# A change to a kernel

A Trainium2 kernel in raw Bass. Each change is traced through the code before it is run; then its result is given, and at the end why.

## The inputs

From the reference program:

~~~python
kernel_name = 'mk_conv_attn_hybrid_d2_conv_nchw512_r2_44bffa'
~~~

The reference program's inputs, by name, type and shape:

~~~text
x: float32 [4, 256, 32, 32]
L0_conv_wq: float32 [32, 256]
L0_conv_wk: float32 [32, 256]
L0_conv_wv: float32 [256, 256]
L0_conv_gamma: float32 [1]
L1_attn_gn_scale: float32 [256]
L1_attn_gn_bias: float32 [256]
L1_attn_w_qkv: float32 [256, 768]
L1_attn_b_qkv: float32 [768]
L1_attn_w_proj: float32 [256, 256]
L1_attn_b_proj: float32 [256]
L1_ffn_Wr: float32 [256, 8]
L1_ffn_br: float32 [8]
L1_ffn_W1: float32 [8, 256, 1024]
L1_ffn_b1: float32 [8, 1024]
L1_ffn_W2: float32 [8, 1024, 256]
L1_ffn_b2: float32 [8, 256]
~~~

## The kernel

This version passes the check below. Parts that the changes do not touch are left out, as marked.

~~~python
from contextlib import ExitStack
import numpy as np
import concourse.bass as bass
from concourse import mybir
F32 = mybir.dt.float32
F32R = mybir.dt.float32r
I32 = mybir.dt.int32
ALU = mybir.AluOpType
ACT = mybir.ActivationFunctionType
AX = mybir.AxisListType
P = 128
B, C, N = 4, 256, 1024
CT = C // P
NB = N // P
HALF = 512
D = 32
NH = C // D
HG = P // D
GROUPS = 32
E, H = 8, 1024
KC = H // P
# ... lines 22 to 24 left out
STACK = 3 * D
ROWS = STACK + 2
LN_EPS, GN_EPS = 1e-5, 1e-5
SCALE = float(1.0 / np.sqrt(D))
RSQRT_SEED = float(0x5F3759DF)
class Steps:
    def __init__(self, eng, sem, base=0):
        self.eng, self.sem, self.base, self.n = eng, sem, base, 0
    def did(self, ins):
        self.n += 1
        ins.then_inc(self.sem, 1)
    def wait(self):
        self.eng.wait_ge(self.sem, self.base + self.n)
def raw(ap):
    return ap.bitcast(F32)
# ... lines 40 to 53 left out
class Phase:
    def __init__(self, nc, ctx, tag):
        self.nc, self.ctx, self.tag = nc, ctx, tag
    def sb(self, name, shape, dt=F32):
        return self.ctx.enter_context(self.nc.sbuf_tensor(self.tag + name, shape, dt))
    def ps(self, name, shape):
        return self.ctx.enter_context(self.nc.psum_tensor(self.tag + name, shape, F32))
    def sems(self, *names):
        got = [self.ctx.enter_context(self.nc.semaphore(self.tag + n)) for n in names]
        return got if len(got) > 1 else got[0]
def over_blocks(row, n):
    return row.rearrange("p (o c) -> p o c", o=1).to_broadcast([P, n, row.shape[-1]])
# ... lines 66 to 70 left out
        last = nc.vector.tensor_scalar(lnt[:, j, :], res[:, j, :], mv[:, j, 0:1], rstd[:, j:j + 1],
                                       ALU.subtract, ALU.mult)
# ... lines 73 to 78 left out
def turn(nc, dst, blocks, ident):
    for j in range(NB):
        last = nc.tensor.transpose(dst[:, j // 4, j % 4 * P:(j % 4 + 1) * P], blocks(j), ident[:, :])
# ... lines 82 to 89 left out
SLOTS = HG
LEAD = NB + NB // 2
EARLY = 2
STACK_DMAS = 5
class Heads:
    def __init__(self, nc, ctx, memory):
        self.nc, self.memory, sems = nc, memory, Phase(nc, ctx, "s_")
        self.stk, self.vh = [], []
        self.slots(range(EARLY))
# ... lines 99 to 102 left out
        self.maxrow_in = [sems.sems(f"maxrow_in{s}") for s in range(SLOTS)]
        self.pe_max, self.pe_maxt, self.a_mrow = sems.sems("pe_max", "pe_maxt", "a_mrow")
        self.v_max, self.v_mh, self.v_split = sems.sems("v_max", "v_mh", "v_split")
    def sb(self, name, shape, dt=F32):
        return self.memory.enter_context(self.nc.sbuf_tensor("s_" + name, shape, dt, side="right"))
    def slots(self, which):
        for s in which:
            self.stk.append([self.sb(f"stk{s}{k}", [ROWS, N], F32R) for k in "nm"])
            self.vh.append(self.sb(f"vh{s}", [P, NB, D]))
    def loaded(self, sem_of, per, t, j):
        return sem_of[j % SLOTS], (t + j // SLOTS + 1) * per
    def load(self, sp, io, t, j):
        h, s = SLOTS * t + j, j % SLOTS
        q, k = (io["qk_scr"][i, bass.ds(h, 1)].rearrange("o s d n -> (o s d) n") for i in range(2))
        for dst, src in ((self.stk[s][0][0:2 * D, :], q), (self.stk[s][0][2 * D:STACK, :], q[0:D, :]),
                         (self.stk[s][1][0:D, :], k[0:D, :]), (self.stk[s][1][D:STACK, :], k)):
            sp.dma_start(raw(dst), src).then_inc(self.stack_in[s], 16)
        sp.dma_start(self.vh[s][:, :, :],
                     io["v_scr"][bass.ds(h, 1)].rearrange("o p (j d) -> p (o j) d", d=D)).then_inc(self.stack_in[s], 16)
    def maxima(self, pe, ps_m, g, s, nb, first=False):
        n_st, m_st = self.stk[s]
        for half in range(2):
            if not first:
                pe.wait_ge(self.v_max, 2 * g + half - 1)
            self.nc.tensor.matmul(ps_m[:, half, :], n_st[0:STACK, nb * P:(nb + 1) * P],
                                  m_st[0:STACK, half * HALF:(half + 1) * HALF], start=True, stop=True).then_inc(self.pe_max, 1)
    def block_max(self, dve, ps_m, g, k, nb):
        for half in range(2):
            dve.wait_ge(self.pe_max, 2 * g + half + 1)
            self.nc.vector.tensor_reduce(self.nmax[k][:, nb, half:half + 1], ps_m[:, half, :], AX.X, ALU.max,
                                         negate=True).then_inc(self.v_max, 1)
    def split_max(self, dve, t, j, first=False):
        h, nm, msplit = SLOTS * t + j, self.nmax[j % 2], self.msplit
        dve.wait_ge(self.v_max, 2 * NB * (h + 1))
# ... lines 137 to 142 left out
        self.nc.vector.tensor_tensor(msplit[:, NB:2 * NB], self.nmaxes[:, :], raw(msplit[:, 0:NB]),
                                     ALU.subtract).then_inc(self.v_split, 1)
    def max_turn(self, pe, dst, ident, t, j):
        pe.wait_ge(self.v_split, SLOTS * t + j + 1)
        self.nc.tensor.transpose(dst[0:2 * NB, 0:P], raw(self.msplit[:, :]), ident[:, :]).then_inc(self.pe_maxt, 1)
    def next_rows(self, act, src, t, j, first=False):
        act.wait_ge(self.pe_maxt, SLOTS * t + j + 1)
        if not first:
            act.wait_ge(*self.loaded(self.maxrow_in, 32, t, j - 1))
        self.nc.scalar.activation(self.mrow[:, :], src[0:2 * NB, 0:P], ACT.Copy).then_inc(self.a_mrow, 1)
    def max_rows(self, sp, t, j):
        sp.wait_ge(self.a_mrow, SLOTS * t + j + 1)
# ... lines 155 to 165 stand in the diff
        b_v1, b_pr, gamma = sb("b_v1", [P, C]), sb("b_pr", [P, C]), sb("gamma", [P, 1])
        x_c, x_t = sb("x_c", [P, CT, N]), [sb(f"x_t{k}", [P, NB, C]) for k in range(2)]
        res, lnt = [sb(f"res{k}", [P, NB, C]) for k in range(2)], sb("lnt", [P, NB, C])
        h_c, vhead = sb("h_c", [P, CT, N]), sb("vhead", [P, NH, NB, D])
        val = [sb(f"val{k}", [P, NB, C + 1]) for k in range(2)]
        stk = [[sb(f"stk{k}{x}", [ROWS, N], F32R) for x in "nm"] for k in range(2)]
        expd = sb("expd", [P, NB, N])
        hi0, lo0 = sb("conv_hi", [2 * D, N], F32R), sb("conv_lo", [2 * D, N], F32R)
# ... lines 174 to 185 left out
        ps_v = ps("ps_v", [P, 2, HALF])
        turned_max, sums = ps_v[0:2 * NB, 0, 0:P], ps_m[:, 0, 0:CT]
        first_in, consts_in, xc_in, stack_in, maxrow_in = sem("first_in", "consts_in", "xc_in", "stack_in", "maxrow_in")
        xt_in = [sem(f"xt_in{k}") for k in range(2)]
        spilled, v_stored = sem("spilled", "v_stored")
        r_stored = [sem(f"r_stored{k}") for k in range(2)]
        pe_qk0, pe_v0, pe_max, pe_maxt = sem("pe_qk0", "pe_v0", "pe_max", "pe_maxt")
        pe_exp, pe_pv0, pe_lnt, pe_gn, pe_qk1, pe_v1 = sem("pe_exp", "pe_pv0", "pe_lnt", "pe_gn", "pe_qk1", "pe_v1")
        a_hi0, a_v0, a_mrow, a_exp, a_h, a_hi = sem("a_hi0", "a_v0", "a_mrow", "a_exp", "a_h", "a_hi")
        v_set, v_step, v_mh, v_lo0, v_max, v_split = sem("v_set", "v_step", "v_mh", "v_lo0", "v_max", "v_split")
# ... lines 196 to 202 stand in the diff
            (w_qk1[:, :, :, :], io["w_qk1"].rearrange("(t p) g m -> p t g m", p=P)),
            (w_v1[:, :, :], io["w_v1"].rearrange("(t p) m -> p t m", p=P)),
            (b_qk1[:, :], io["b_qk1"]), (gnw[:, :, :], io["gnw"]),
            (b_v1[:, :], io["b_v1"].partition_broadcast(P)),
            (b_pr[:, :], io["b_pr"].partition_broadcast(P)),
# ... lines 208 to 210 left out
        with nc.Block() as block:
            @block.sync
            def _(sp):
                def image_in(b):
                    sp.dma_start(x_c[:, :, :], io["x_c"][b].rearrange("(t p) n -> p t n", p=P)).then_inc(xc_in, 16)
                def stacks(b):
# ... lines 217 to 219 left out
                    n_st, m_st = stk[b % 2]
                    q_hi, q_lo, k_hi, k_lo = hi0[0:D, :], lo0[0:D, :], hi0[D:2 * D, :], lo0[D:2 * D, :]
                    for st, parts in ((n_st, (k_hi, k_lo, k_hi)), (m_st, (q_hi, q_hi, q_lo))):
                        for r, part in enumerate(parts):
                            sp.dma_start(raw(st[r * D:(r + 1) * D, :]), raw(part)).then_inc(stack_in, 16)
                def max_rows(b):
                    sp.wait_ge(a_mrow, b + 1)
                    for part in range(2):
                        sp.dma_start(raw(stk[b % 2][0][STACK + part:STACK + part + 1, :]),
                                     raw(mrow[part * NB:(part + 1) * NB, :])).then_inc(maxrow_in, 16)
                def next_image(b):
                    if b < B:
                        sp.wait_ge(pe_v0, PIECES * b)
                        image_in(b)
# ... lines 234 to 239 stand in the diff
                    sp.wait_ge(v_v1, 2 * b + 2)
                    sp.dma_start(io["v_scr"][b * NH:(b + 1) * NH].rearrange("h p x -> p h x"),
                                 vhead[:, :, :, :].rearrange("p h j d -> p h (j d)")).then_inc(v_stored, 16)
                sp.dma_start(w_qk0[:, :, :], io["w_qk0"].rearrange("(t p) m -> p t m", p=P)).then_inc(first_in, 16)
                image_in(0)
                sp.dma_start(w_v0[:, :, :], io["w_v0"].rearrange("(t p) m -> p t m", p=P)).then_inc(first_in, 16)
                for dst, src in consts:
                    sp.dma_start(dst, src).then_inc(consts_in, 16)
                stacks(0)
                next_image(1)
                max_rows(0)
# ... lines 251 to 271 stand in the diff
                sp.wait_ge(spilled, 16 * 8 * B)
            @block.gpsimd
            def _(pool):
                def image_in(b):
                    pool.dma_start(x_t[b % 2][:, :, :], io["x_t"][b].rearrange("(j p) c -> p j c", p=P)).then_inc(xt_in[b % 2], 16)
# ... lines 277 to 279 left out
                for b in range(B):
# ... lines 281 to 287 left out
                    if b + 2 < B:
                        pool.wait_ge(v_res0, NB * b + NB)
                        image_in(b + 2)
            @block.scalar
            def _(act):
                def project(b):
# ... lines 294 to 296 left out
                    nc.scalar.activation(hi0[:, :], flat(ps_m[0:2 * D]), ACT.Copy).then_inc(a_hi0, 1)
                def values_piece(b, n):
# ... lines 299 to 301 left out
                    nc.scalar.activation(val[b % 2][:, 2 * n:2 * n + 2, 0:C],
                                         ps_v[:, n % 2, :].rearrange("p (j c) -> p j c", c=C), ACT.Copy).then_inc(a_v0, 1)
                def max_rows(b):
                    act.wait_ge(pe_maxt, b + 1)
                    if b:
                        act.wait_ge(maxrow_in, 32 * b)
                    nc.scalar.activation(mrow[:, :], turned_max, ACT.Copy).then_inc(a_mrow, 1)
# ... lines 309 to 316 left out
                def heads_in(b):
                    act.wait_ge(v_gab, b + 1)
                    if b:
                        act.wait_ge(pe_v1, 2 * b)
                    for t in range(CT):
# ... lines 322 to 327 stand in the diff
                        nc.scalar.activation(hi[it][:, :], flat(ps_e[it % 2]), ACT.Identity,
                                             bias=b_qk1[:, it:it + 1]).then_inc(a_hi, 1)
                act.wait_ge(consts_in, all_consts)
                project(0)
                for n in range(PIECES):
                    values_piece(0, n)
                for b in range(-1, B):
                    if b >= 1:
                        heads_in(b - 1)
                    if b + 1 < B:
                        max_rows(b + 1)
                        if b + 2 < B:
# ... lines 340 to 346 stand in the diff
                    pe.wait_ge(xc_in, 16 * b + 16)
                    if b:
                        pe.wait_ge(v_max, NB * b)
                    for half in range(2):
                        for t in range(CT):
                            last = nc.tensor.matmul(ps_m[0:2 * D, half, :], w_qk0[:, t, :],
                                                    x_c[:, t, half * HALF:(half + 1) * HALF], start=(t == 0), stop=(t == CT - 1))
                    last.then_inc(pe_qk0, 1)
                def values_piece(b, n):
                    if b and n < 2:
                        pe.wait_ge(a_v0, PIECES * b)
                        pe.wait_ge(a_mrow, b)
                        if b >= 2:
                            pe.wait_ge(v_res0, NB * (b - 1))
                    if n >= 2:
                        pe.wait_ge(a_v0, PIECES * b + n - 1)
                    for j in range(2):
                        for t in range(CT):
                            last = nc.tensor.matmul(ps_v[:, n % 2, j * C:(j + 1) * C],
# ... lines 366 to 368 left out
                def maxima(b, nb):
                    n_st, m_st = stk[b % 2]
                    if nb == 0:
                        pe.wait_ge(stack_in, 96 * b + 96)
                    if b + nb:
                        pe.wait_ge(v_max, b * NB + nb)
                    for half in range(2):
                        last = nc.tensor.matmul(ps_m[:, half, :], n_st[0:STACK, nb * P:(nb + 1) * P],
                                                m_st[0:STACK, half * HALF:(half + 1) * HALF], start=True, stop=True)
                    last.then_inc(pe_max, 1)
                def max_turn(b):
                    pe.wait_ge(v_split, b + 1)
                    if b == 0:
                        pe.wait_ge(a_v0, PIECES)
                    else:
                        pe.wait_ge(v_res0, NB * b - 1)
                    nc.tensor.transpose(turned_max, raw(msplit[:, :]), ident[:, :]).then_inc(pe_maxt, 1)
                def scores(b, m):
                    n_st, m_st = stk[b % 2]
                    if m == 0:
                        pe.wait_ge(maxrow_in, 32 * b + 32)
# ... lines 390 to 399 left out
                def outputs(b, j):
# ... lines 401 to 403 left out
                    if j >= 2:
                        pe.wait_ge(v_res0, NB * b + j - 1)
                    elif b == B - 1:
                        pe.wait_ge(v_res0, NB * b + j - 1)
                    for m in range(NB):
                        last = nc.tensor.matmul(ps_v[:, j % 2, 0:C + 1], expd[:, m, j * P:(j + 1) * P],
                                                val[b % 2][:, m, :], start=(m == 0), stop=(m == NB - 1))
                    last.then_inc(pe_pv0, 1)
                def norms(b, part):
                    if part == 0:
                        pe.wait_ge(v_ln, b + 1)
                        for t in range(CT):
                            turn(nc, ps_e[t], lambda j: lnt[:, j, t * P:(t + 1) * P], ident).then_inc(pe_lnt, 1)
                    else:
# ... lines 418 to 424 stand in the diff
                def heads_qk(b, it):
                    pe.wait_ge(a_h, 2 * b + 2)
                    if it >= 2:
                        pe.wait_ge(v_lo, 4 * b + it - 1)
                    for half in range(2):
                        for t in range(CT):
                            last = nc.tensor.matmul(ps_e[it % 2][:, half, :], w_qk1[:, t, it, :],
# ... lines 432 to 434 left out
                def heads_v(b, q):
                    pe.wait_ge(v_lo, 4 * b + 3 + q)
                    by_token(nc, ps_e[q], h_c, w_v1, q).then_inc(pe_v1, 1)
                precedes = {2: [(norms, 1)], 3: [(norms, 2)]}
                follows = {0: [(norms, 0)], 5: [(heads_qk, 0), (heads_qk, 1)], 6: [(heads_qk, 2), (heads_qk, 3)],
                           7: [(heads_v, 0), (heads_v, 1)]}
# ... lines 441 to 444 left out
                pe.wait_ge(v_set, 1)
# ... lines 446 to 448 left out
                for b in range(-1, B):
                    for j in range(NB if b >= 0 else 0):
                        outputs(b, j)
                        if b:
                            for part, n in precedes.get(j, ()):
                                part(b - 1, n)
                        if b + 1 < B:
                            maxima(b + 1, j)
                        if b:
                            for part, n in follows.get(j, ()):
                                part(b - 1, n)
                    if b + 1 < B:
                        max_turn(b + 1)
                        if b + 2 < B:
                            project(b + 2)
                        for m in range(NB):
# ... lines 465 to 482 stand in the diff
                    nc.vector.memset(raw(hd.stk[s][1][STACK:ROWS, :]), 1.0)
                for k in range(2):
                    nc.vector.memset(raw(stk[k][1][STACK:ROWS, :]), 1.0)
                    last = nc.vector.memset(val[k][:, :, C:C + 1], 1.0)
                last.then_inc(v_set, 1)
                st = Steps(dve, v_step)
                def project(b):
                    dve.wait_ge(a_hi0, b + 1)
                    nc.vector.tensor_tensor(lo0[:, :], flat(ps_m[0:2 * D]), raw(hi0[:, :]), ALU.subtract).then_inc(v_lo0, 1)
                def block_max(b, nb):
                    dve.wait_ge(pe_max, b * NB + nb + 1)
                    nc.vector.tensor_reduce(nmax[b % 2][:, nb:nb + 1], ps_m[:, :, :], AX.XY, ALU.max, negate=True).then_inc(v_max, 1)
                def split_max(b):
                    dve.wait_ge(v_max, b * NB + NB)
# ... lines 497 to 500 left out
                    nc.vector.tensor_tensor(msplit[:, NB:2 * NB], nmax[b % 2][:, :], raw(msplit[:, 0:NB]), ALU.subtract).then_inc(v_split, 1)
                def residual(b, j):
# ... lines 503 to 507 left out
                    st.did(nc.vector.reciprocal(rc[:, :], ps_v[:, j % 2, C:C + 1]))
# ... lines 509 to 511 left out
                    nc.vector.scalar_tensor_tensor(res[b % 2][:, j, :], ps_v[:, j % 2, 0:C], rg[:, :], x_t[b % 2][:, j, :],
                                                   ALU.mult, ALU.add).then_inc(v_res0, 1)
                    dve.wait_ge(v_res0, NB * b + j + 1)
# ... lines 515 to 521 left out
                def norms(b, part):
                    if part == 0:
# ... lines 524 to 532 left out
                    elif part == 1:
# ... lines 534 to 551 left out
                def heads_qk(b, it):
                    dve.wait_ge(a_hi, 4 * b + it + 1)
                    nc.vector.scalar_tensor_tensor(lo[it][:, :], flat(ps_e[it % 2]), b_qk1[:, it:it + 1],
                                                   raw(hi[it][:, :]), ALU.add, ALU.subtract).then_inc(v_lo, 1)
                def heads_v(b, q):
# ... lines 557 to 559 left out
                    nc.vector.tensor_tensor(vhead[:, :, 4 * q:4 * q + 4, :].rearrange("p h j d -> p j h d"),
                                            flat(ps_e[q]).rearrange("p (j h d) -> p j h d", h=NH, d=D),
                                            b_v1[:, :].rearrange("p (o h d) -> p o h d", o=1, d=D).to_broadcast([P, 4, NH, D]),
                                            ALU.add).then_inc(v_v1, 1)
                precedes = {2: [(norms, 1)], 3: [(norms, 2)]}
                follows = {0: [(norms, 0)], 5: [(heads_qk, 0), (heads_qk, 1)], 6: [(heads_qk, 2), (heads_qk, 3)],
                           7: [(heads_v, 0), (heads_v, 1)]}
# ... lines 567 to 572 left out
                for b in range(B):
                    for j in range(NB):
                        if b:
                            for part, n in precedes.get(j, ()):
                                part(b - 1, n)
                        if b + 1 < B:
                            block_max(b + 1, j)
                            if j == NB - 1:
                                split_max(b + 1)
                        residual(b, j)
                        if b:
                            for part, n in follows.get(j, ()):
                                part(b - 1, n)
# ... lines 586 to 596 stand in the diff
def head_phase(nc, io, keep, sems, hd):
    with ExitStack() as ctx:
        ph = Phase(nc, ctx, "h_")
        sb, ps, sem = ph.sb, ph.ps, ph.sems
# ... lines 601 to 607 stand in the diff
        osum = sb("osum", [P, HALF])
        outh = [sb(f"outh{k}", [P, NB, D]) for k in range(2)]
        padding = keep["padding"]
        rc8 = [sb(f"rc8{k}", [P, 2, 4]) for k in range(2)]
        ps_m = ps("ps_m", [P, 2, HALF])
        ps_e = [ps(f"ps_e{k}", [P, 2, HALF]) for k in range(2)]
        ps_o = [ps(f"ps_o{k}", [P, HALF]) for k in range(2)]
        stack_in, maxrow_in = hd.stack_in, hd.maxrow_in
# ... lines 616 to 623 stand in the diff
        def stream(eng, head):
            head(0, 0, first=True)
            with eng.Fori(0, HEADS // SLOTS - 1) as t:
                for j in range(1, SLOTS + 1):
                    head(t, j)
            for j in range(1, SLOTS):
                head(HEADS // SLOTS - 1, j, left=SLOTS - 1 - j)
# ... lines 631 to 638 stand in the diff
                    sp.dma_start(io["o_scr"][bass.ds(t + j // HG, 1), :, :, j % HG * D:(j % HG + 1) * D].rearrange("o p j d -> p (o j) d"),
                                 outh[j % 2][:, :, :]).then_inc(out_stored[j % 2], 16)
                def head(t, j, first=False, left=SLOTS):
                    h = SLOTS * t + j
                    if not first:
                        if left >= SLOTS - 1:
                            sp.wait_ge(pe_exp, NB * h)
                            sp.wait_ge(pe_pv, NB * h)
                            hd.load(sp, io, t, j + SLOTS - 1)
                        store(t, j - 1)
                    if left >= 1:
                        hd.max_rows(sp, t, j + 1)
                for j in range(EARLY, SLOTS):
                    hd.load(sp, io, 0, j)
                stream(sp, head)
                for dst, src in consts:
                    sp.dma_start(dst, src).then_inc(sems["consts_in"], 16)
                vals_load(sp, io, keep, sems, 0)
                res_load(sp, io, keep, sems, 0)
                store(HEADS // SLOTS - 1, SLOTS - 1)
                for k in range(2):
# ... lines 660 to 665 stand in the diff
                pool.wait_ge(pad_in, 16)
                pool.dma_start(io["t_scr"][B * N:B * N + P, :], padding[:, 0:C]).then_inc(sems["zeroed"], 16)
                for e in range(E):
                    pool.wait_ge(pe_exp, NB * (3 * e + 2))
                    pool.dma_start(keep["w1"][:, e], io["w1"][e].rearrange("(t p) m -> p t m", p=P)).then_inc(sems["w_in"], 16)
                    pool.dma_start(keep["w2"][:, e], io["w2"][e].rearrange("(k p) m -> p k m", p=P)).then_inc(sems["w_in"], 16)
            @block.scalar
            def _(act):
# ... lines 674 to 678 left out
                def head(t, j, first=False, left=SLOTS):
                    h = SLOTS * t + j
                    for m in range(NB):
# ... lines 682 to 685 left out
                        if m == 1 and not first:
                            outputs(t, j - 1)
                        if m == 4 and left >= 1:
                            hd.next_rows(act, ps_o[(j + 1) % 2], t, j + 1)
                stream(act, head)
# ... lines 691 to 699 stand in the diff
                    for half in range(2):
                        last = nc.tensor.matmul(ps_e[m % 2][:, half, :], m_st[:, m * P:(m + 1) * P],
                                                n_st[:, half * HALF:(half + 1) * HALF], start=True, stop=True)
                    last.then_inc(pe_exp, 1)
                def outputs(t, j):
                    pe.wait_ge(a_o, SLOTS * t + j + 1)
                    for q in range(4):
                        last = nc.tensor.transpose(ps_o[j % 2][:, q * P:(q + 1) * P], osum[:, q * P:(q + 1) * P], ident[:, :])
                    last.then_inc(pe_ot, 1)
                def values(s, k, m):
                    for half in range(2):
                        for kind, w in enumerate((vh[s][:, m, :], ones[:, :])):
                            c = (2 * half + kind) * D
                            mm = nc.tensor.matmul(ps_o[k][c:c + D, :], w, expd[:, m % RING, half * HALF:(half + 1) * HALF],
                                                  start=(m == 0), stop=(m == NB - 1))
                    mm.then_inc(pe_pv, 1)
                def head(t, j, first=False, left=SLOTS):
                    h = SLOTS * t + j
                    for i in range(NB):
                        if i == 0:
                            pe.wait_ge(*hd.loaded(maxrow_in, 32, t, j))
                        if not (first and i < 2):
                            pe.wait_ge(a_exp, NB * h + i - 1)
                        scores(j % SLOTS, i)
# ... lines 724 to 731 stand in the diff
                        if i == 3 and not first:
                            outputs(t, j - 1)
                        if i == 4 and left >= 1:
                            if not first:
                                pe.wait_ge(v_norm, h)
                            hd.max_turn(pe, ps_o[(j + 1) % 2], ident, t, j + 1)
                stream(pe, head)
                for m in range(NB - LAG, NB):
                    pe.wait_ge(a_exp, NB * (HEADS - 1) + m + 1)
                    values(SLOTS - 1, 1, m)
# ... lines 742 to 750 stand in the diff
                    turned = ps_o[j % 2][:, :].rearrange("p (t a k d) -> p a t k d", t=4, a=2, k=2)
                    nc.vector.reciprocal(rc8[j % 2][:, :, :], turned[:, :, :, 1, 0]).then_inc(v_rc, 1)
                    dve.wait_ge(v_rc, h + 1)
                    dve.wait_ge(out_stored[j % 2], 16 * (SLOTS // 2 * t + j // 2 + 1))
                    nc.vector.tensor_tensor(outh[j % 2][:, :, :].rearrange("p (a t) d -> p a t d", a=2),
                                            turned[:, :, :, 0, :],
                                            rc8[j % 2][:, :, :].rearrange("p a (t o) -> p a t o", o=1).to_broadcast([P, 2, 4, D]),
                                            ALU.mult).then_inc(v_norm, 1)
                def head(t, j, first=False, left=SLOTS):
                    h = SLOTS * t + j
                    for i in range(NB):
                        ahead = 1 if i < NB // 2 else 2
                        if left >= ahead:
                            hd.block_max(dve, ps_m, NB * h + LEAD + i, (j + ahead) % 2, (i + NB // 2) % NB)
                        if i == 3:
                            if left >= 1:
                                hd.split_max(dve, t, j + 1)
# ... lines 768 to 779 left out
def output_phase(nc, io, keep, sems):
    with ExitStack() as ctx:
        ph = Phase(nc, ctx, "c_")
        sb, ps, sem = ph.sb, ph.ps, ph.sems
        ident, b_rt, w_pr, w_rt, vals_t, lnt = (keep[n] for n in ("ident", "b_rt", "w_pr", "w_rt", "vals_t", "lnt"))
        token_id = sb("token_id", [P, TB], I32)
        before, allones = sb("before", [P, P]), sb("allones", [P, P])
# ... lines 787 to 796 left out
        ps_v = [ps(f"ps_v{k}", [P, 2, HALF]) for k in range(2)]
# ... lines 798 to 800 left out
        t_stored, ids_in, g_ids, region_in = sem("t_stored", "ids_in", "g_ids", "region_in")
        v_onehot, pe_count = sem("v_onehot", "pe_count")
        consts_in, vals_in, res_in = sems["consts_in"], sems["vals_in"], [sems[f"res_in{k}"] for k in range(2)]
        pe_vt, pe_pr, pe_l2t, pe_rt = sem("pe_vt", "pe_pr", "pe_l2t", "pe_rt")
        a_vt, a_l2t = sem("a_vt", "a_l2t")
        v_step, v_res1, v_l2, v_rt = sem("v_step", "v_res1", "v_l2", "v_rt")
        all_consts = 16 * 3
        with nc.Block() as block:
            @block.sync
            def _(sp):
                res_load(sp, io, keep, sems, 1)
                sp.dma_start(token_id[:, :], io["token_id"]).then_inc(ids_in, 16)
                for dst, name in ((before[:, :], "before"), (allones[:, :], "allones"), (expert_rev[:, :], "expert_rev"),
# ... lines 814 to 832 left out
            def _(act):
                def outputs(b):
                    for t in range(CT):
# ... lines 836 to 838 left out
                        nc.scalar.activation(vals_c[:, t, :], flat(ps_v[t]), ACT.Copy).then_inc(a_vt, 1)
# ... lines 840 to 853 left out
            def _(pe):
                pe.wait_ge(consts_in, all_consts)
                def turn_vals(b):
# ... lines 857 to 859 left out
                    for t in range(CT):
                        turn(nc, ps_v[t], lambda j: vals_t[:, t, j, :], ident).then_inc(pe_vt, 1)
                def project(b):
                    pe.wait_ge(a_vt, CT * b + CT)
                    for q in range(2):
                        by_token(nc, ps_v[q], vals_c, w_pr, q).then_inc(pe_pr, 1)
                def route(b):
# ... lines 867 to 869 left out
                    for half in range(2):
                        n = 2 * b + half
                        for t in range(CT):
                            if n:
                                pe.wait_ge(a_l2t, 2 * n + t - 1)
                            for j in range(4):
                                last = nc.tensor.transpose(ps_l[t][:, j * P:(j + 1) * P],
                                                           lnt[:, b * NB + 4 * half + j, t * P:(t + 1) * P], ident[:, :])
# ... lines 878 to 885 left out
                def count(b):
                    oh = onehot[:, :, :].rearrange("p t e -> p (t e)")
                    pe.wait_ge(v_onehot, b + 1)
                    for n, w in enumerate((before, allones)):
# ... lines 890 to 905 left out
            def _(dve):
# ... lines 907 to 913 left out
                def residual(b):
                    r = res[b % 2]
                    for q in range(2):
                        dve.wait_ge(pe_pr, 2 * b + q + 1)
                        dve.wait_ge(res_in[b % 2], 16 * (b // 2 + 1))
                        nc.vector.tensor_tensor(r[:, 4 * q:4 * q + 4, :], flat(ps_v[q]).rearrange("p (j c) -> p j c", c=C),
# ... lines 920 to 955 left out
def expert_phase(nc, io, keep, sems):
    with ExitStack() as ctx:
        def sb(name, shape, dt=F32):
            return ctx.enter_context(nc.sbuf_tensor(name, shape, dt))
        def ps(name, shape):
            return ctx.enter_context(nc.psum_tensor(name, shape, F32))
        def sem(name):
            return ctx.enter_context(nc.semaphore(name))
        w1, w2, prior = keep["w1"], keep["w2"], keep["prior"]
        ident = keep["ident"]
        expert_no, region, row_no = sb("expert_no", [P, E]), sb("region", [P, E]), sb("row_no", [P, 1])
        steps128, tile_no = sb("steps128", [P, TB]), sb("tile_no", [P, TILES])
        bias = keep["res0"][:, :, :].rearrange("p j c -> p (j c)")[0:2 * E, 0:H + C]
        bias_hi = keep["vals_t"][:, :, :, :].rearrange("p t j c -> p (t j c)")[0:2 * E, 0:H + C].bitcast(F32R)
        bias_mask = sb("bias_mask", [2 * E, 1])
        expert_of = sb("expert_of", [P, 1])
        bias_st = sb("bias_st", [2 * E, H + C], F32R)
# ... lines 973 to 982 left out
        hid, hid_c = flat_vals[:, 0:H], flat_vals[:, H:2 * H].rearrange("p (k n) -> p k n", n=P)
# ... lines 984 to 988 left out
        consts_in, bias_in = sem("consts_in2"), sem("bias_in")
        scattered, xs_in, g_taken = sems["scattered"], sem("xs_in"), sem("g_taken")
        t_in, out_stored, g_ids = sem("t_in"), sem("out_stored"), sem("g_ids")
        g_pause = sem("g_pause")
        v_step, v_pad, v_start = sem("v_step2"), sem("v_pad"), sem("v_start")
        v_pick_all, v_bias = sem("v_pick_all"), sem("v_bias")
        v_xs, v_hid, v_ys = sem("v_xs"), sem("v_hid"), sem("v_ys")
        v_pick = [sem(f"v_pick{k}") for k in (1, 2)]
        pe_xs, pe_hid, pe_hidt, pe_ys = sem("pe_xs"), sem("pe_hid"), sem("pe_hidt"), sem("pe_ys")
        a_gelu = sem("a_gelu")
# ... lines 999 to 1001 left out
        with nc.Block() as block:
            @block.sync
            def _(sp):
                for dst, name in consts:
                    sp.dma_start(dst[:, :], io[name]).then_inc(consts_in, 16)
                for dup in range(2):
                    sp.dma_start(bias[dup * E:(dup + 1) * E, 0:H], io["b1"]).then_inc(bias_in, 16)
                    sp.dma_start(bias[dup * E:(dup + 1) * E, H:H + C], io["b2"]).then_inc(bias_in, 16)
# ... lines 1010 to 1021 left out
            def _(pool):
# ... lines 1023 to 1026 left out
                for e in range(E):
                    pool.indirect_dma_start(io["xs_scr"][:, :], bass.IndirectOffsetOnAxis(ap=pad_pos[:, e:e + 1], axis=0),
                                            keep["padding"][:, :], None).then_inc(scattered, 16)
# ... lines 1030 to 1036 left out
                def scatter():
                    pool.indirect_dma_start(io["out"][:, :], bass.IndirectOffsetOnAxis(ap=id_out[:, :], axis=0),
                                            ys[:, :], None).then_inc(out_stored, 16)
# ... lines 1040 to 1056 left out
                def done(i, last=False):
                    pool.wait_ge(out_stored, 16 * i + 16)
# ... lines 1059 to 1075 left out
            def _(dve):
# ... lines 1077 to 1114 left out
                nc.vector.scalar_tensor_tensor(bias_st[:, :], raw(bias_hi), bias_mask[:, :], bias,
# ... lines 1116 to 1121 left out
                def result(i, first=False):
                    dve.wait_ge(pe_ys, i + 1)
                    if not first:
                        dve.wait_ge(out_stored, 16 * i)
# ... lines 1126 to 1150 left out
            def _(pe):
# ... lines 1152 to 1155 left out
                def tokens(i):
                    pe.wait_ge(xs_in, 16 * i + 16)
                    for t in range(CT):
                        last = nc.tensor.transpose(ps_x[:, t * P:(t + 1) * P], xs[:, t * P:(t + 1) * P], ident[:, :])
                    last.then_inc(pe_xs, 1)
                def first_layer(i):
# ... lines 1162 to 1164 left out
                    for half in range(2):
                        cols = slice(half * HALF, (half + 1) * HALF)
                        nc.tensor.matmul(ps_h[:, half, :], pick[0][:, :], bias_st[:, cols], start=True, stop=False)
                        for t in range(CT):
                            last = nc.tensor.matmul(ps_h[:, half, :], xs_c[:, t, :],
                                                    w1[:, bass.ds(e, 1), t, cols].rearrange("p o n -> p (o n)"),
                                                    start=False, stop=(t == CT - 1))
                    last.then_inc(pe_hid, 1)
                def turn_hidden(i):
                    pe.wait_ge(a_gelu, i + 1)
                    for k in range(KC):
                        last = nc.tensor.transpose(ps_t[:, k // 4, k % 4 * P:(k % 4 + 1) * P], hid[:, k * P:(k + 1) * P], ident[:, :])
                    last.then_inc(pe_hidt, 1)
                def second_layer(i, first=False):
# ... lines 1179 to 1182 left out
                    nc.tensor.matmul(ps_y[:, 0:C], pick[1][:, :], bias_st[:, H:H + C], start=True, stop=False)
                    pe.wait_ge(v_hid, i + 1)
                    for k in range(KC):
                        last = nc.tensor.matmul(ps_y[:, 0:C], hid_c[:, k, :],
                                                w2[:, bass.ds(e, 1), k, :].rearrange("p o n -> p (o n)"),
                                                start=False, stop=(k == KC - 1))
# ... lines 1189 to 1212 left out
                with act.Fori(1, TILES) as i:
                    gelu(i)
def program(nc, io):
    for n, shape in (("qk_scr", [2, B * NH, 2, D, N]),
                     ("v_scr", [B * NH, P, NB * D]), ("o_scr", [B * CT, P, NB, P]),
# ... lines 1218 to 1230 stand in the diff
        during_heads.close()
        keep.update(kept((("lnt", [P, TB, C + 1]), ("prior", [P, TB + 1, E]))))
        keep["pos"] = ctx.enter_context(nc.sbuf_tensor("pos", [P, TB], I32))
        output_phase(nc, io, keep, sems)
        expert_phase(nc, io, keep, sems)
def kernel(**inputs):
# ... lines 1237 to 1241 left out
    get = lambda n: _np.asarray(inputs[n])
    wqkv = get("L1_attn_w_qkv").reshape(C, NH, 3, D)
    bqkv = get("L1_attn_b_qkv").reshape(NH, 3, D)
    part = _np.arange(P)
    f = _np.float32
    arrays = {
        "x_c": x, "x_t": x.transpose(0, 2, 1),
        "w_qk0": _np.concatenate([get("L0_conv_wq"), get("L0_conv_wk")]).T, "w_v0": get("L0_conv_wv").T,
        "gamma": get("L0_conv_gamma"),
        "w_qk1": wqkv[:, :, 0:2].reshape(C, 2, HG, 2, D).transpose(0, 1, 3, 2, 4).reshape(C, 4, P),
        "b_qk1": bqkv[:, 0:2].reshape(2, HG, 2, D).transpose(0, 2, 1, 3).reshape(4, P).T,
        "w_v1": wqkv[:, :, 2].reshape(C, C), "b_v1": bqkv[:, 2].reshape(C),
        "gnw": _np.stack([get("L1_attn_gn_scale").reshape(CT, P), get("L1_attn_gn_bias").reshape(CT, P)], -1).transpose(1, 0, 2),
        "w_pr": get("L1_attn_w_proj"), "b_pr": get("L1_attn_b_proj"),
        "w_rt": get("L1_ffn_Wr"), "b_rt": get("L1_ffn_br"),
        "w1": get("L1_ffn_W1"), "b1": get("L1_ffn_b1"), "w2": get("L1_ffn_W2"), "b2": get("L1_ffn_b2"),
        "ident": _np.eye(P, dtype=f),
        "gmat": (part[:, None] // (C // GROUPS) == part[None, :] // (C // GROUPS)).astype(f) / f(C // GROUPS),
        "before": (part[:, None] < part[None, :]).astype(f), "allones": _np.ones((P, P), f),
        "expert_rev": _np.tile(_np.arange(E, 0, -1, dtype=f), (P, 1)),
        "expert_no": _np.tile(_np.arange(E, dtype=f), (P, 1)), "region": _np.tile(_np.arange(E, dtype=f) * REGION, (P, 1)),
        "row_no": part.astype(f)[:, None],
        "expert_of": (part % E).astype(f)[:, None],
        "bias_mask": -(_np.arange(2 * E) >= E).astype(f)[:, None],
        "steps128": _np.tile(_np.arange(TB, dtype=f) * P, (P, 1)),
        "token_id": (part[:, None] + P * _np.arange(TB)[None, :]).astype(_np.int32),
        "pad_id": (B * N + part[:, None]).astype(_np.int32),
# ... lines 1269 to 1271 left out
    feed, io = {}, {}
    for name, a in arrays.items():
        a = _np.ascontiguousarray(a)
        feed[f"in_{name}"] = a
        io[name] = nc.dram_tensor(f"in_{name}", a.shape, _mybir.dt.from_np(a.dtype), kind="ExternalInput").ap()
# ... lines 1277 to 1281 left out
~~~

## The check

Each version is built for the chip and then run in the instruction-level simulator with its race detector on. The run must end, and the outputs must be finite and agree with the reference within bounds. A version can fail by a data race, a semaphore race, a deadlock, NaN or inf, wrong values, a read of memory that it has not written, or a refusal by the build. The simulator fills memory that was never written with NaN and refuses most reads of bytes that still belong to an earlier tile. The race detector takes semaphore waits and drains, with what follows from them, as order. Queue order serves between TensorE's matmuls and transposes, except in the row-tile case below; on another engine it does not order a compute instruction's write after an earlier compute instruction's read, whatever the distance. It also counts as data races, when nothing orders them, two engines on one PSUM bank and 32-partition quadrant, reads included; two matmuls from different row tiles of one tiling mode into one bank and quadrant; and two Pool instructions in which different Q7 cores both read or both write the same 16 partitions, the cores being counted from each operand's start partition. A wait on an engine's compute instruction covers its earlier compute instructions. Most reads of SBUF or PSUM bytes last written under another tensor's name are refused, padding included.

## Change 1, to the kernel above

~~~diff
--- before.py
+++ after.py
@@ -155,11 +155,11 @@
         for part in range(2):
             sp.dma_start(raw(self.stk[j % SLOTS][0][STACK + part:STACK + part + 1, :]),
                          raw(self.mrow[part * NB:(part + 1) * NB, :])).then_inc(self.maxrow_in[j % SLOTS], 16)
-def conv_phase(nc, io, hd):
+def conv_phase(nc, io, keep, hd):
     with ExitStack() as ctx:
         ph = Phase(nc, ctx, "a_")
         sb, ps, sem = ph.sb, ph.ps, ph.sems
-        ident, gmat = sb("ident", [P, P]), sb("gmat", [P, P])
+        ident, gmat = keep["ident"], sb("gmat", [P, P])
         w_qk0, w_v0 = sb("w_qk0", [P, CT, 2 * D]), sb("w_v0", [P, CT, C])
         w_qk1, w_v1 = sb("w_qk1", [P, CT, 4, P]), sb("w_v1", [P, CT, C])
         b_qk1, gnw = sb("b_qk1", [P, 4]), sb("gnw", [P, CT, 2])
@@ -196,7 +196,7 @@
         v_res0, v_ln, v_gst, v_gd1, v_gdev, v_gab = sem("v_res0", "v_ln", "v_gst", "v_gd1", "v_gdev", "v_gab")
         v_lo, v_v1, v_sums, g_res = sem("v_lo", "v_v1", "v_sums", "g_res")
         PIECES = 4
-        HEAD_BLOCKS = (2, 0, 2, 4, 0, 2, 2, 0)
+        HEAD_BLOCKS = (2, 2, 2, 1, 1, 1, 1, 1, 1)
         assert sum(HEAD_BLOCKS) == LEAD
         consts = [
             (ident[:, :], io["ident"]), (gmat[:, :], io["gmat"]),
@@ -234,6 +234,8 @@
                 def heads_out(b):
                     for it in range(4):
                         g, k = it // 2, it % 2
+                        if b == B - 1 and it == 3:
+                            hd.max_rows(sp, 0, 0)
                         sp.wait_ge(v_lo, 4 * b + it + 1)
                         for part, s in enumerate((hi, lo)):
                             sp.dma_start(io["qk_scr"][k, b * NH + g * HG:b * NH + (g + 1) * HG, part], raw(s[it][:, :])).then_inc(spilled, 16)
@@ -251,21 +253,19 @@
                 stacks(1)
                 next_image(2)
                 for b in range(B):
-                    if b:
-                        heads_out(b - 1)
-                    if b == 1:
+                    if b == 2:
                         sp.wait_ge(spilled, 128)
                         sp.wait_ge(v_stored, 16)
                         for j in range(EARLY):
                             hd.load(sp, io, 0, j)
+                    if b:
+                        heads_out(b - 1)
                     if b + 1 < B:
                         max_rows(b + 1)
                     if b + 2 < B:
                         stacks(b + 2)
                         next_image(b + 3)
                 heads_out(B - 1)
-                hd.max_rows(sp, 0, 0)
-                sp.wait_ge(hd.maxrow_in[0], 32)
                 for k in range(2):
                     sp.wait_ge(r_stored[k], 16 * B // 2)
                 sp.wait_ge(v_stored, 16 * B)
@@ -322,6 +322,8 @@
                         nc.scalar.activation(h_c[:, t, :], flat(ps_e[t]), ACT.Identity,
                                              scale=gab[:, 0, t:t + 1], bias=gab[:, 1, t:t + 1]).then_inc(a_h, 1)
                     for it in range(4):
+                        if b == B - 1 and it == 3:
+                            hd.next_rows(act, ps_v[:, 0, :], 0, 0, first=True)
                         act.wait_ge(pe_qk1, 4 * b + it + 1)
                         if b:
                             act.wait_ge(spilled, 128 * b)
@@ -340,7 +342,6 @@
                             project(b + 2)
                         exponentials(b + 1, after=(b + 2 < B))
                 heads_in(B - 1)
-                hd.next_rows(act, ps_v[:, 0, :], 0, 0, first=True)
             @block.tensor
             def _(pe):
                 def project(b):
@@ -418,7 +419,7 @@
                         if b + 2 < B:
                             pe.wait_ge(v_max, NB * (b + 2) + part + 1)
                         elif b == B - 1:
-                            pe.wait_ge(hd.v_max, 2 * sum(HEAD_BLOCKS[:part + 1]))
+                            pe.wait_ge(hd.v_max, 2 * sum(HEAD_BLOCKS[:part]))
                         pe.wait_ge(*((v_gst, 2 * b + 2), (v_gdev, b + 1))[part - 1])
                         nc.tensor.matmul(sums, gmat[:, :], (mvc[:, :, 0], gw[:, :])[part - 1], start=True, stop=True).then_inc(pe_gn, 1)
                         pe.wait_ge(v_sums, 2 * b + part)
@@ -465,18 +466,19 @@
                             scores(b + 1, m)
                             if 1 <= m <= PIECES and b + 2 < B:
                                 values_piece(b + 2, m - 1)
-                for j in range(NB):
-                    for part, n in precedes.get(j, []) + follows.get(j, []):
-                        part(B - 1, n)
-                    first = sum(HEAD_BLOCKS[:j])
-                    for g in range(first, first + HEAD_BLOCKS[j]):
+                last_image = [(norms, n) for n in range(3)] + [(heads_qk, n) for n in range(4)] + [(heads_v, n) for n in range(2)]
+                for i, (part, n) in enumerate(last_image):
+                    part(B - 1, n)
+                    first = sum(HEAD_BLOCKS[:i])
+                    for g in range(first, first + HEAD_BLOCKS[i]):
                         if g % NB == 0:
                             pe.wait_ge(*hd.loaded(hd.stack_in, 16 * STACK_DMAS, 0, g // NB))
                         if g == 0:
                             pe.wait_ge(v_max, NB * B)
                         hd.maxima(pe, ps_m, g, g // NB, g % NB, first=(g == 0))
-                pe.wait_ge(v_res0, NB * B)
-                hd.max_turn(pe, ps_v[:, 0, :], ident, 0, 0)
+                    if (part, n) == (heads_qk, 2):
+                        pe.wait_ge(v_res0, NB * B)
+                        hd.max_turn(pe, ps_v[:, 0, :], ident, 0, 0)
             @block.vector
             def _(dve):
                 for s in range(EARLY):
@@ -586,11 +588,11 @@
                     first_norm(b)
                     if b + 2 < B:
                         project(b + 2)
-                for j in range(NB):
-                    for part, n in precedes.get(j, []) + follows.get(j, []):
-                        part(B - 1, n)
-                    first = sum(HEAD_BLOCKS[:j])
-                    for g in range(first, first + HEAD_BLOCKS[j]):
+                last_image = [(norms, n) for n in range(3)] + [(heads_qk, n) for n in range(4)] + [(heads_v, n) for n in range(2)]
+                for i, (part, n) in enumerate(last_image):
+                    part(B - 1, n)
+                    first = sum(HEAD_BLOCKS[:i])
+                    for g in range(first, first + HEAD_BLOCKS[i]):
                         hd.block_max(dve, ps_m, g, g // NB, g % NB)
                         if g == NB - 1:
                             hd.split_max(dve, 0, 0, first=True)
@@ -601,7 +603,7 @@
         HEADS = B * NH
         LAG = 2
         RING = 4
-        ident, ones = keep["ident"], sb("ones", [P, D])
+        ident, ones, spare_ones = keep["ident"], sb("ones", [P, D]), sb("spare_ones", [P, D])
         hd.slots(range(EARLY, SLOTS))
         stk, vh = hd.stk, hd.vh
         expd = sb("expd", [P, RING, N])
@@ -616,8 +618,8 @@
         out_stored = [sem(f"out_stored{k}") for k in range(2)]
         pe_exp, pe_pv, pe_ot = sem("pe_exp", "pe_pv", "pe_ot")
         a_exp, a_o = sem("a_exp", "a_o")
-        v_set, v_rc, v_norm = sem("v_set", "v_rc", "v_norm")
-        g_zero, pad_in = sem("g_zero", "pad_in")
+        v_rc, v_norm = sem("v_rc", "v_norm")
+        g_set, g_zero, pad_in = sem("g_set", "g_zero", "pad_in")
         consts = [(keep["b_rt"][:, :], io["b_rt"].partition_broadcast(P)),
                   (keep["w_pr"][:, :, :], io["w_pr"].rearrange("(t p) m -> p t m", p=P)),
                   (keep["w_rt"][:, :, :], io["w_rt"].rearrange("(t p) m -> p t m", p=P))]
@@ -631,8 +633,8 @@
         with nc.Block() as block:
             @block.sync
             def _(sp):
-                sp.dma_start(ident[:, :], io["ident"]).then_inc(out_stored[0], 16)
-                sp.dma_start(ones[:, :], io["allones"][:, 0:D]).then_inc(out_stored[1], 16)
+                for k, tile in enumerate((ones, spare_ones)):
+                    sp.dma_start(tile[:, :], io["allones"][:, 0:D]).then_inc(out_stored[k], 16)
                 def store(t, j):
                     h = SLOTS * t + j
                     sp.wait_ge(v_norm, h + 1)
@@ -660,6 +662,9 @@
                     sp.wait_ge(out_stored[k], 16 * (HEADS // 2 + 1))
             @block.gpsimd
             def _(pool):
+                for s in range(EARLY, SLOTS):
+                    nc.gpsimd.memset(raw(stk[s][1][STACK:ROWS, :]), 1.0).then_inc(g_set, 1)
+                    pool.wait_ge(g_set, s - EARLY + 1)
                 nc.gpsimd.memset(padding[:, 0:C], 0.0).then_inc(g_zero, 1)
                 pool.dma_start(padding[:, C:C + 1].bitcast(I32), io["pad_id"]).then_inc(pad_in, 16)
                 pool.wait_ge(g_zero, 1)
@@ -691,9 +696,6 @@
                 outputs(HEADS // SLOTS - 1, SLOTS - 1)
             @block.tensor
             def _(pe):
-                for k in range(2):
-                    pe.wait_ge(out_stored[k], 16)
-                pe.wait_ge(v_set, 1)
                 nc.tensor.transpose(ps_o[1][:, 0:P], ident[:, :], ident[:, :]).then_inc(pe_ot, 1)
                 def scores(s, m):
                     n_st, m_st = stk[s]
@@ -724,8 +726,12 @@
                         ahead = 1 if i < NB // 2 else 2
                         if left >= ahead:
                             if i == NB // 2:
+                                if first:
+                                    pe.wait_ge(g_set, SLOTS - EARLY)
                                 pe.wait_ge(*hd.loaded(stack_in, 16 * STACK_DMAS, t, j + 2))
                             hd.maxima(pe, ps_m, NB * h + LEAD + i, (j + ahead) % SLOTS, (i + NB // 2) % NB)
+                        if first and i == LAG:
+                            pe.wait_ge(out_stored[0], 16)
                         if not (first and i < LAG):
                             values(j % SLOTS if i >= LAG else (j - 1) % SLOTS,
                                    j % 2 if i >= LAG else (j - 1) % 2, (i - LAG) % NB)
@@ -742,9 +748,6 @@
                 outputs(HEADS // SLOTS - 1, SLOTS - 1)
             @block.vector
             def _(dve):
-                for s in range(EARLY, SLOTS):
-                    last = nc.vector.memset(raw(stk[s][1][STACK:ROWS, :]), 1.0)
-                last.then_inc(v_set, 1)
                 def norm(t, j):
                     h = SLOTS * t + j
                     dve.wait_ge(pe_ot, h + 2)
@@ -1218,13 +1221,14 @@
                      ("r_scr", [B, N, C]), ("t_scr", [B * N + P, C]), ("xs_scr", [E * REGION, C + 1])):
         io[n] = nc.dram_tensor(n, shape, F32, kind="Internal").ap()
     with ExitStack() as ctx:
+        def kept(names):
+            return {n: ctx.enter_context(nc.sbuf_tensor(n, shape, F32)) for n, shape in names}
+        keep = kept([("ident", [P, P])])
         during_heads = ctx.enter_context(ExitStack())
         heads = Heads(nc, ctx, during_heads)
-        conv_phase(nc, io, heads)
-        def kept(names):
-            return {n: ctx.enter_context(nc.sbuf_tensor(n, shape, F32)) for n, shape in names}
+        conv_phase(nc, io, keep, heads)
         sems = {n: ctx.enter_context(nc.semaphore(n)) for n in ("zeroed", "w_in", "scattered", "v_pos", "consts_in", "vals_in", "res_in0", "res_in1")}
-        keep = kept((("w1", [P, E, CT, H]), ("w2", [P, E, KC, C]), ("ident", [P, P]), ("padding", [P, C + 1])))
+        keep.update(kept((("w1", [P, E, CT, H]), ("w2", [P, E, KC, C]), ("padding", [P, C + 1]))))
         keep.update(kept((("b_rt", [P, E]), ("w_pr", [P, CT, C]), ("w_rt", [P, CT, E]),
                           ("vals_t", [P, CT, NB, P]), ("res0", [P, NB, C]))))
         head_phase(nc, io, keep, sems, heads)
~~~

### Trace

1. The hunks in order.
- `conv_phase` takes `keep`, and `ident` becomes `keep["ident"]` instead of a conv tile.
- `HEAD_BLOCKS` becomes nine entries.
- `heads_out` issues `hd.max_rows(sp, 0, 0)` before `it == 3` of the last image.
- The early `hd.load` calls move from b == 1 to b == 2, before `heads_out`. The tail `max_rows` and its `maxrow_in[0]` wait go.
- `heads_in` calls `hd.next_rows` before `it == 3`, and the tail call goes.
- The `norms` wait on PE uses `HEAD_BLOCKS[:part]`.
- PE and DVE walk `last_image`. `max_turn` moves behind `heads_qk` 2.
- The head phase adds `spare_ones`, replaces `v_set` with `g_set`, and drops the `ident` load.
- Pool does the memsets of rows 96 and 97 of slots 2 and 3. The PE waits move.
- `program` allocates `ident` first.

2. Is `HEAD_BLOCKS` consistent with `LEAD`? 2+2+2+1·6 = 12, and LEAD = 8+4 = 12. `last_image` has 3+4+2 = 9 entries. The blocks are: norms 0 has g 0,1; norms 1 has 2,3; norms 2 has 4,5; qk0 has 6; qk1 has 7; qk2 has 8; qk3 has 9; v0 has 10; v1 has 11. PE and DVE share the list, so their orders agree.

3. Can `sums` (bank `ps_m[:, 0]`) collide with the head maxima? PE norms 1 now waits `hd.v_max` ≥ 2·2 = 4. That is both halves of blocks 0 and 1, which were issued just before. Norms 2 waits for 2·4 = 8, blocks 0 to 3. Neither counts a block that PE has yet to issue, so neither wait blocks itself. In the other direction, block 2 overwrites bank 0 after DVE read `sums`: `pe.wait_ge(v_sums, 2 * b + part)` follows the matmul, 7 and 8 for b = 3. Inside `maxima`, g = 2 half 0 waits v_max 3, which is block 1 half 0 read; half 1 waits 4. The first block waits `v_max` of conv ≥ 32.

4. Does the PE–DVE–ACT chain close on itself? DVE runs qk0, block 6, qk1, block 7, then `split_max` (g == 7), qk2, block 8. PE runs qk2 after `v_lo` ≥ 13 (DVE qk0), then block 8 with `v_max` 15 and 16, then `max_turn` with `v_split` ≥ 1 and `v_res0` ≥ 32. DVE reaches the split after qk1, which needs `a_hi` 14. ACT supplies that at it = 1, before its new wait. DVE qk2 needs `a_hi` 15, from it = 2, also earlier. ACT at it = 3 waits `pe_maxt` ≥ 1, which PE gives before qk3. PE qk3 needs `v_lo` 14. DVE qk3 needs `a_hi` 16, which ACT gives after `next_rows`. There is no cycle.

5. Is SP stuck? At it == 3 it waits `a_mrow` ≥ 1, raised by ACT before `hi[3]`. Neither needs a store SP has yet to issue: ACT at b = 3 asks `spilled` ≥ 384, which is `heads_out(0..2)`, all issued earlier.

6. Is bank 0 of `ps_v` free when `max_turn` writes it? Its last readers are the residuals of image 3, and `v_res0` ≥ 32 covers all of them. `heads_qk` and `heads_v` write `ps_e`. ACT's read follows `pe_maxt`, and nothing printed writes `ps_v` afterwards in that phase.

7. The maximum row DMA writes partitions 96 and 97 of `stk[0][0]`. Maxima read `n_st[0:STACK]`, partitions 0 to 95, so a concurrent read does not meet it. The tail wait on `maxrow_in[0]` is gone, so nothing in conv waits on this DMA's own semaphore. Its tensors and semaphore belong to `hd`. PE's first score waits `hd.loaded(maxrow_in, 32, 0, 0)` = 32, and ACT's next write of `mrow` waits the same 32 in `next_rows` with j = 1. Both accesses are covered.

8. Early loads at b == 2: at that point only `heads_out(0)` has been issued, 8 stores = 128 on `spilled` and one = 16 on `v_stored`. Both waits need the full count, so no later increment can stand in. Heads 0 and 1 lie in image 0. ACT for image 1 asks only for 128, already issued; image 2 asks 256, from `heads_out(1)`, which comes right after in the same trip. PE waits for 80 per slot at g = 0 and g = 8.

9. `ident`: written in conv by the `consts` DMA under the kept name, and read in head, output and expert phases under that name. ACT waits `consts_in, all_consts` in conv; the PE wait there lies among lines left out, but conv already transposed with a tile loaded the same way. Allocation puts it at the bottom of the left side, below everything conv pops, so the stack order holds. No other on-chip tensor printed is named `ident`; the DRAM one is `in_ident`.

10. Head-phase space, bytes per partition: w1 and w2 131072, ident 512, padding 1028, b_rt 32, w_pr 2048, w_rt 64, vals_t 8192, res0 8192: 151140. Stacks 32768 and vh 4096: 188004. The small head tiles in left-out lines are around 740. ones and spare_ones 256, expd 16384, osum 2048, outh 2048, rc8 64: about 209540 against about 208 KiB usable (the Trainium skill's SBUF page). Growth is 128 bytes, and it fits.

11. Pool memsets: partitions 96 and 97 start on a quadrant, in SBUF, 4-byte elements. Memset s = 2 increments `g_set` to 1 and Pool waits 1; s = 3 gives 2 and waits 2. The next memset, `padding` from partition 0, puts another core on partitions 96 to 111 than an operand starting at 96 does. The wait for 2 stands between them, as the GPSIMD page asks where cores may differ. `hd.load` writes rows 0 to 95 of the same tiles, disjoint.

12. Who reads rows 96 and 97 of `stk[2][1]` first? `maxima` stops at row 95; `scores(2, 0)` comes at j = 2. PE has waited `g_set` ≥ 2 at first, i == 4, where `left` = 4 ≥ `ahead` = 2, so the branch is taken. Slots 0 and 1 were set in conv by DVE behind `v_set`.

13. `ones`: the first `values` call is at first, i == 2. The wait `out_stored[0]` ≥ 16 sits immediately before it. Could a store supply the 16? `store(0, 0)` needs `v_norm` ≥ 1, which needs outputs that PE issues after this wait, so only the ones load can. DVE's norm(0,1) needs `out_stored[1]` ≥ 16, now met by `spare_ones`. Totals: 1 + 16 per semaphore, matching the final `16 * (HEADS // 2 + 1)`. Nothing reads `spare_ones`.

14. The removed head `v_set` had its printed wait on PE removed too. Lines 674 to 678 and others are left out, so no use there can be judged. PE's opening transpose now reads only `ident`, complete since conv, and writes `ps_o[1]` with no earlier printed user in the phase.

15. No printed line yields a fault. The riskiest new access is the row DMA whose own semaphore is not waited for before the phase boundary, closed by PE's wait for 32 on `maxrow_in[0]`. Next is the Pool-written ones rows, closed by `pe.wait_ge(g_set, SLOTS - EARLY)`. The forecast is a pass.

Verdict before the run: it passes the check (chance of passing: 86 in 100).

### Result

The version passed the check.

## Why change 1 passed

A near version failed with a data race:

~~~text
RaceCondition: Serialization hazard (Pool instruction with Q7 core 0 writing SBUF partitions 96-111 then Pool instruction with Q7 core 6 writing SBUF partitions 96-111): the earlier instruction is Pool instruction #23 and engine Pool is only synchronized with Pool instructions through #21 when the current instruction issues; two Q7 cores both reading, or both writing, the same 16 SBUF partitions at the same time can corrupt data and hang the Pool engine (seen on trn2 hardware). Make the Pool engine wait for the earlier instruction's completion before it issues the current one.
Earlier instruction:
[cut]
~~~

From that version to this one:

~~~diff
--- before.py
+++ after.py
@@ -665,4 +665,5 @@
                 for s in range(EARLY, SLOTS):
                     nc.gpsimd.memset(raw(stk[s][1][STACK:ROWS, :]), 1.0).then_inc(g_set, 1)
+                    pool.wait_ge(g_set, s - EARLY + 1)
                 nc.gpsimd.memset(padding[:, 0:C], 0.0).then_inc(g_zero, 1)
                 pool.dma_start(padding[:, C:C + 1].bitcast(I32), io["pad_id"]).then_inc(pad_in, 16)
~~~

The easiest place to break is the new Pool work. `nc.gpsimd.memset(raw(stk[s][1][STACK:ROWS, :]), 1.0)` starts at partition 96. Cores are counted from the operand's start, so core 0 writes rows 96 and 97. The next Pool compute instruction, `nc.gpsimd.memset(padding[:, 0:C], 0.0)`, starts at partition 0, so there core 6 writes partitions 96 to 111.

The rule comes from the message: two Q7 cores both writing the same 16 partitions need the earlier instruction's completion waited for. The bytes differ, and that does not help. The GPSIMD page adds that consecutive Pool instructions are no barrier between cores.

`pool.wait_ge(g_set, s - EARLY + 1)` keeps it right: at s = 3 it waits for 2, so both stack memsets are complete before the padding memset issues. The near version lacks just this line, and its message names core 0, then core 6, on partitions 96-111; the earlier instruction, #23, is likely the s = 3 memset. The wait for 1 separates two memsets on the same core 0. PE's own `pe.wait_ge(g_set, SLOTS - EARLY)` orders the reader and holds nothing on Pool.

On a chip. No chip run of this version is shown, and a pass in the simulator leaves that open.

The trace in hindsight. The forecast was right, and step 11 decided it: both start partitions, the changed core and the wait for 2. One attribution there is false: "as the GPSIMD page asks where cores may differ". That page asks for a wait where a Pool instruction reads what another core wrote; the write-write rule is in the check and the message. The other printed counts hold on recount: 12 blocks, waits of 4 and 8, 384 spilled, 80 per slot, 151140 and 188004 bytes. Step 9's load wait on PE, step 10's 740 bytes and step 14's `v_set` uses rested on left-out lines. The pass settles for the build and simulator that the wait, the space and the removal of `v_set` suffice, along with the row DMA of step 7, whose own semaphore is waited for only in the head phase; it does not confirm the figure of 740 itself.

To carry over. When memsets move to Pool, count each operand's Q7 cores from its start partition, and check that Pool itself waits for completion, or drains, before a later Pool instruction has another core write the same 16 partitions, even where the bytes differ.
